# A change to a kernel

A Trainium2 kernel in raw Bass for eight cores. Each change is traced through the code before it is run; then its result is given, and at the end why.

## The inputs

The reference program's inputs, by name, type and shape, before any split over the cores:

~~~text
x: float32 [8, 224, 512]
ctx_1024: float32 [8, 750, 512]
L0_attn_Wq: float32 [512, 512]
L0_attn_Wkv_short: float32 [512, 1024]
L0_attn_Wkv_long: float32 [512, 1024]
L0_attn_Wo: float32 [512, 512]
L0_attn_mix_weight: float32 []
L0_attn_decay_factor: float32 []
L0_xattn_Wq: float32 [512, 512]
L0_xattn_Wkv: float32 [1024, 512]
L0_xattn_Wo: float32 [512, 512]
L0_ffn_router_w: float32 [512, 4]
L0_ffn_router_b: float32 [4]
L0_ffn_wq: float32 [4, 512, 512]
L0_ffn_bq: float32 [4, 512]
L0_ffn_wk: float32 [4, 512, 512]
L0_ffn_bk: float32 [4, 512]
L0_ffn_wv: float32 [4, 512, 512]
L0_ffn_bv: float32 [4, 512]
L0_ffn_wo: float32 [4, 512, 512]
L0_ffn_bo: float32 [4, 512]
~~~

## The kernel

This version passes the check below. Parts that the changes do not touch are left out, as marked.

~~~python
from contextlib import ExitStack
import concourse.bass as bass
from concourse import mybir
ALU = mybir.AluOpType
ACT = mybir.ActivationFunctionType
AX = mybir.AxisListType
F32 = mybir.dt.float32
F32R = mybir.dt.float32r
CORES, L, D, H, E, C = 8, 224, 512, 16, 4, 750
HD = D // H
T = L // 2
QT = L // T
KC = D // 128
M = KC
R = 128 // HD
# ... lines 16 to 22 left out
NST = 2
NPV = 2
SPLIT_ROWS = 3 * HD
DMA = 16
class BankRing:
    def __init__(self, tiles, order, new_sem, name):
        self.tiles, self.at = tiles, {job: i for i, job in enumerate(order)}
# ... lines 30 to 43 left out
class Chain:
    def __init__(self, eng, sem):
        self.eng, self.sem, self.k = eng, sem, 0
    def add(self, ins):
# ... lines 48 to 65 left out
class Stage:
    def __init__(self, name, new_sem, passes, key_tiles, key_size, scale, slots, score_jobs, max_row, rows):
        self.passes, self.kt, self.ks, self.scale, self.slots = passes, key_tiles, key_size, scale, slots
        self.score_jobs, self.max_row, self.rows = score_jobs, max_row, rows
        self.tiles = passes * R * key_tiles
        self.pv_uses = 1 + passes * R
        def s(what):
            return new_sem(f"{name}_{what}")
        self.loaded = s("loaded")
        self.normed = s("normed")
        self.high_ready = s("high_ready")
        self.stack_ready = [s(f"stack_ready{r}") for r in range(R)]
        self.score_ready = s("score_ready")
        self.score_read = s("score_read")
        self.max_turned = s("max_turned")
        self.max_in_stack = s("max_in_stack")
        self.st_ready = s("st_ready")
        self.exp_done = s("exp_done")
        self.p_used = s("p_used")
        self.pv_free = s("pv_free")
        self.dve_chain = s("dve_chain")
        self.o_ready = s("o_ready")
# ... lines 88 to 91 left out
    for job in jobs:
# ... lines 93 to 97 left out
        for j, job in enumerate(jobs):
# ... lines 99 to 111 left out
        mm = pe.matmul(o, a, b, start=(i == 0), stop=(i == len(products) - 1))
    return mm
def pe_channels(pe, ring, job, j, w, xnt, tiles=range(2), half_way=None):
    for c in tiles:
# ... lines 116 to 118 left out
        mm = pe_products(pe, ring.bank(job)[:, c * L:(c + 1) * L],
                         [([part[:, k, m * 128:(m + 1) * 128] for part in w], [part[:, k, :] for part in xnt])
                          for k in range(KC)], half_way if c == 0 else None)
        if c == 1:
            mm.then_inc(ring.ready, 1)
def pe_values(pe, ring, job, t, w, src, size):
    take_bank(pe, ring, job)
    pe_products(pe, ring.bank(job)[0:size, :],
                [([part[:, k, t * size:(t + 1) * size] for part in src], [part[:, k, :] for part in w])
                 for k in range(KC)]).then_inc(ring.ready, 1)
# ... lines 129 to 131 left out
def pe_take_scores(pe, g, n, k):
    if k == 0:
        pe.wait_ge(g.exp_done, n * g.tiles + NST)
    elif k >= NST:
        pe.wait_ge(g.score_read, n * g.score_jobs + (k - NST + 1))
def pe_scores(pe, g, st, n, p, r, j, q_stack, k_stack, rows, decay):
    job = (p * R + r) * (M // 2) + j
    pe_take_scores(pe, g, n, job)
    for a in range(2):
        for q in range(QT):
            o = st[job % NST][0:T, a, q * L:(q + 1) * L]
            mm = pe.matmul(o, q_stack[0:rows, r, 2 * j + a, q * T:(q + 1) * T], k_stack[0:rows, r, 2 * j + a, :],
# ... lines 144 to 147 left out
def pe_turn_maxima(pe, g, n, pv, neg_max, ident):
    pe.wait_ge(g.score_read, (n + 1) * g.score_jobs)
    pe.wait_ge(g.pv_free, n * g.pv_uses + 1)
    for p in range(g.passes):
        for q in range(QT):
            mm = pe.transpose(pv[0][0:H, p * L + q * T:p * L + (q + 1) * T], neg_max[:, p, q, :], ident[0:T, 0:T])
    mm.then_inc(g.max_turned, 1)
def pe_value_products(pe, g, bank, r, t, ones, v, p, with_sums=True):
    for sums in range(1 + with_sums):
        for m in range(M):
            head = R * m + r
            left = ones[0:g.ks, :] if sums else v[0:g.ks, t, head * HD:(head + 1) * HD]
# ... lines 160 to 166 stand in the diff
        if i >= NST:
            fill(i - NST)
        pe.wait_ge(g.exp_done, n * g.tiles + (i + 1))
        if i < g.tiles:
            p, r, t = tiles[i]
            for m in range(M):
                o = st[i % NST][0:g.ks, m // 2, (m % 2) * L:(m % 2 + 1) * L]
                mm = pe.matmul(o, k_stacks[p][0:g.rows[p], r, m, t * g.ks:(t + 1) * g.ks],
                               q_stack[0:g.rows[p], r, m, :], start=True, stop=not decays[p])
# ... lines 176 to 187 stand in the diff
    for r in range(R):
        group_done(q, r)
        mm = pe.matmul(ring.bank(job)[0:T, 0:D // 2], o[:, r, q * T:(q + 1) * T], w[:, r, columns(h)],
                       start=(r == 0), stop=(r == R - 1))
# ... lines 192 to 204 left out
    return slice(h * (D // 2), (h + 1) * (D // 2))
def halves_of_rows():
    return [slice(q, q + 1) for q in range(QT)]
def act_transposed(act, ring, job, j, xnt):
# ... lines 209 to 220 stand in the diff
        c.normalised += 1
        dve.bn_aggr(c.mean_var[:, q, :], c.stats[:, q, 0:groups, :].rearrange("p g s -> p (g s)")
                    ).then_inc(c.root_in, 1)
    veps, root, inv, rstd, step = (t[:, rows] for t in (c.veps, c.root, c.inv, c.rstd, c.step))
    dve.wait_ge(c.root_in, c.normalised)
    chain.add(dve.tensor_scalar(veps, c.mean_var[:, rows, 1], EPS, None, ALU.add))
    dve.wait_ge(c.root_out, c.normalised)
    chain.link(dve.reciprocal(inv, root))
    for q in range(rows.start, rows.stop):
        chain.add(dve.scalar_tensor_tensor(out=c.step[:, q:q + 1], in0=c.inv[:, q:q + 1], scalar=c.veps[:, q:q + 1],
                                           in1=c.inv[:, q:q + 1], op0=ALU.mult, op1=ALU.mult))
    chain.wait()
    chain.link(dve.tensor_scalar(step, step, -0.5, 1.5, ALU.mult, ALU.add))
# ... lines 234 to 238 left out
def dve_maxima(dve, g, st, n, p, r, j, neg_max):
    job = (p * R + r) * (M // 2) + j
    dve.wait_ge(g.score_ready, n * g.score_jobs + (job + 1))
    dve.tensor_reduce(neg_max[:, p, :, M * r + 2 * j:M * r + 2 * j + 2], st[job % NST][0:T, :, 0:2 * L]
                      .rearrange("p a (q n) -> p q a n", q=QT), AX.X, ALU.max, negate=True
                      ).then_inc(g.score_read, 1)
def dve_max_rows(dve, g, n, pv, max_row):
    dve.wait_ge(g.max_turned, n + 1)
    dve.tensor_copy(max_row[:, 0:g.passes, :].rearrange("h p n -> h (p n)"), pv[0][0:H, 0:g.passes * L]
                    ).then_inc(g.pv_free, 1)
def dve_residual(dve, normed, chain, ring, stage, c):
    for q, rows in enumerate(halves_of_rows()):
        for h in range(2):
            job, part = f"{stage}.out{2 * q + h}", c.x_sb[:, q, columns(h)]
            wait_done(dve, ring, job)
            dve.tensor_tensor(part, part, ring.bank(job)[0:T, 0:D // 2], ALU.add).then_inc(ring.freed(job), 1)
            wait_read(dve, ring, job)
            chain.add(dve.bn_stats(c.stats[:, q, h, :], part))
# ... lines 257 to 263 stand in the diff
            group = p * R + r
# ... lines 265 to 270 stand in the diff
                                     in1=bank[:, 0:L], op0=ALU.mult, op1=ALU.mult).then_inc(g.pv_free, 1)
            dve.wait_ge(g.pv_free, 3 + group)
            if p:
                o_chain.link(dve.tensor_tensor(o, o, weighted[:], ALU.add))
def dve_norm_split(dve, g, n, chain, o_chain, pv, recip, weighted, o_split, ahead_of):
    for r in range(R):
        bank = pv[r % NPV]
        ahead_of(r)
        dve.wait_ge(g.p_used, n * g.tiles + ((r + 1) * g.kt + g.slots))
        spans = [slice(0, L)] if r < R - 1 else [slice(q * T, (q + 1) * T) for q in range(QT)]
        for span in spans:
            high, low = o_split[:, 0, r, span], o_split[:, 1, r, span]
            chain.link(dve.reciprocal(recip[:, span], bank[:, L:2 * L][:, span]))
            dve.tensor_tensor(high, recip[:, span], bank[:, span], ALU.mult)
            product = dve.tensor_tensor(weighted[:, span], recip[:, span], bank[:, span], ALU.mult)
# ... lines 286 to 290 left out
            o_chain.link(dve.tensor_tensor(low, weighted[:, span], high.bitcast(F32), ALU.subtract))
def load_max_rows(eng, g, n, q_stack, max_row):
    eng.wait_ge(g.pv_free, n * g.pv_uses + 2)
    for p in range(g.passes):
        row = g.max_row + p
        eng.dma_start(q_stack[row:row + 1, :, :, :].rearrange("o r m n -> o (r m) n").bitcast(F32),
                      max_row[:, p, :].bitcast(F32)).then_inc(g.max_in_stack, DMA)
def load_stack(eng, ready, r, stack, high, low, high_blocks, low_block):
    src = slice(HD * r, HD * (r + 1))
    for block in high_blocks:
        eng.dma_start(stack[HD * block:HD * (block + 1), r, :, :].bitcast(F32), high[src, :, :].bitcast(F32)
                      ).then_inc(ready, DMA)
    eng.dma_start(stack[HD * low_block:HD * (low_block + 1), r, :, :].bitcast(F32), low[src, :, :].bitcast(F32)
# ... lines 304 to 315 left out
class Common:
    def __init__(self, nc, ctx):
        def sb(name, shape, dt=F32):
            return ctx.enter_context(nc.sbuf_tensor(name, shape, dt))
        self.bank_pair = ctx.enter_context(nc.psum_tensor("bank", [128, NA, 512], F32))
        self.bank = [self.bank_pair[:, i, :] for i in range(NA)]
        self.st_all = ctx.enter_context(nc.psum_tensor("st", [128, 2 * NST, 512], F32))
        self.st = [self.st_all[:, 2 * i:2 * i + 2, :] for i in range(NST)]
        self.pv = [ctx.enter_context(nc.psum_tensor(f"pv{i}", [128, 512], F32)) for i in range(NPV)]
# ... lines 325 to 338 left out
        self.router_w, self.router_bias = sb("router_w", [128, KC, E]), sb("router_bias", [T, E])
# ... lines 340 to 342 left out
        self.new_sem = lambda name: ctx.enter_context(nc.semaphore(name))
# ... lines 344 to 346 left out
        self.ones = sb("ones", [128, HD])
# ... lines 348 to 350 left out
        with ExitStack() as raw_scope:
            self.w = raw_scope.enter_context(nc.sbuf_tensor("w", [128, 5, KC, D], F32))
        self.w_split = sb("w_split", [128, 5, KC, D], F32R)
        self.raw_loaded = [ctx.enter_context(nc.semaphore(f"raw_loaded{i}")) for i in range(RAWS)]
        with ExitStack() as first_scope:
            self.w_first = [first_scope.enter_context(nc.sbuf_tensor(f"w_first_{half}", [128, KC, D], F32R))
                            for half in ("high", "low")]
def attentions(nc, c, x_in, a_weights, mix, decay, dist_in, ident_in, ctx_in, x_weights, cos_in, sin_in, rot_in,
               e_weights, router_w, router_b, value_bias):
    with ExitStack() as ctx:
        def sb(name, shape, dt=F32, scope=ctx):
            return scope.enter_context(nc.sbuf_tensor(name, shape, dt))
        new_sem = c.new_sem
        def outs(stage):
            return [f"{stage}.out{i}" for i in range(2 * QT)]
        names_a = ("q", "ks", "kl")
        split_a = [f"a.{name}{j}" for name in names_a for j in range(2)]
        values_a = [f"a.{name}{q}" for name in ("vs", "vl") for q in range(QT)]
        along_scores = ["x.k0", "x.k1", "x.rk0", "x.k2", "x.rk1", "x.k3", "x.rk2", "x.k4"]
        at_turn = ["x.rk3", "x.k5"]
        along_tiles = {0: ["x.rk4", "x.k6"], 2: ["x.rk5", "x.k7"], 4: ["x.rk6"], 6: ["x.rk7"]}
# ... lines 372 to 374 left out
        order = (["a.xnt0", "a.xnt1"] + split_a + values_a + along_scores + at_turn
                 + [job for jobs in along_tiles.values() for job in jobs] + at_join + outs("a") + at_norm
                 + ["x.xnt0", "x.xnt1"] + queries_x + ["x.rq0", "x.rq1"] + at_stack
                 + along_x + ["x.max0"] + outs("x"))
        turned = [job for job in order if job[:3] in ("x.r",) or job[2] == "r"]
# ... lines 380 to 386 stand in the diff
        x_loaded = [new_sem(f"a_x_loaded{q}") for q in range(QT)]
        knobs_loaded, dist_loaded = new_sem("a_knobs_loaded"), new_sem("a_dist_loaded")
        a_w_loaded = {name: new_sem(f"a_w_loaded_{name}") for name in ("q", "ks", "vs", "kl", "vl", "out")}
        x_w_loaded = {name: new_sem(f"x_w_loaded_{name}") for name in ("q", "k", "v", "out")}
        ctx_loaded = new_sem("x_ctx_loaded")
# ... lines 392 to 403 left out
        summed = new_sem("x_summed")
# ... lines 405 to 410 left out
        with ExitStack() as raw_scope:
            ctx_raw = sb("x_ctx", [128, KC, C], F32, raw_scope)
        ctx_low = sb("x_ctx_low", [128, KC, C], F32R)
# ... lines 414 to 416 left out
        q_stack = sb("q_stack", [128, R, M, L], F32R)
        o_sb = sb("o", [128, R, L])
        xnt_rot = sb("xnt_rot", [128, KC * L])
        xnt = xnt_rot[:].rearrange("p (k n) -> p k n", k=KC)
        sin_part = xnt_rot[:].rearrange("p (s n) -> p s n", s=2)
        recip, weighted = sb("recip", [128, L]), sb("weighted", [128, L])
# ... lines 423 to 425 left out
        knobs, alpha = sb("a_knobs", [128, 2]), sb("a_alpha", [128, 2])
        slope, slope_high, is_flat = sb("a_slope", [128, 1]), sb("a_slope_high", [128, 1], F32R), sb("a_is_flat", [128, 1])
        key_scale, exp_scale = sb("a_key_scale", [128, 1]), sb("a_exp_scale", [128, 1])
        with ExitStack() as early_scope:
            w_halves = [[sb(f"a_w_{half}{i}", [128, KC, D], F32R, early_scope) for half in ("high", "low")]
# ... lines 431 to 437 stand in the diff
            high = {name: sb(f"a_{name}_high", [128, M, L], F32R, self_scope) for name in names_a}
# ... lines 439 to 444 stand in the diff
        k_stack = sb("x_k_stack", [128, R, M, C], F32R)
        a_w = {name: w[:, i, :, :] for i, name in enumerate(("q", "ks", "kl", "out"))} | {
            name: w_values[name][:] for name in w_values}
        x_w = {name: w[:, i, :, :] for name, i in (("k", 4), ("q", 0), ("v", 1), ("out", 2))}
        x_high, x_low = ({name: c.w_split[:, i, :, :] for name, i in places}
                         for places in ((("k", 2), ("v", 4)), (("k", 4), ("v", 1))))
        split_weights = ["ks", "kl", "vs", "vl"]
        a_w_parts = {name: w_halves[i % 2] for i, name in enumerate(split_weights)}
        split_behind = {None: "ks", "a.q1": "kl", "a.ks1": "vs", "a.kl1": "vl"}
        decays = [(diagonal, distances), None]
# ... lines 455 to 458 left out
        p_x, pair_space = spaces[:x.slots], spaces[x.slots:x.slots + 2]
        x_pairs = x.tiles // 2 - 1
# ... lines 461 to 474 left out
        def steps_of(job):
            return [(job, k) for k in range(1 if job[2] == "r" else KC)]
        def spread(jobs, places):
            steps = [step for job in jobs for step in steps_of(job)]
            return [steps[i * len(steps) // places:(i + 1) * len(steps) // places] for i in range(places)]
        beside_a = spread(along_scores, jobs_a)
# ... lines 481 to 485 left out
        for i in range(R * group_tiles):
            x_order.append(("tile", i))
            left = jobs_x - first_mixed
            jobs = [("job", first_mixed + k) for k in range(i * left // mixed_tiles, (i + 1) * left // mixed_tiles)
# ... lines 490 to 492 left out
            issued = first_mixed + min(i + 1, mixed_tiles) * left // mixed_tiles
# ... lines 494 to 498 left out
        spare = NST
        def job_slot(k):
            return k % NST if k < first_mixed else (spare if (k - first_mixed) % 2 else NST - 1)
# ... lines 502 to 509 left out
        def _(sp):
# ... lines 511 to 528 left out
            for p in range(2):
                row = a.max_row + p
                load(k_stacks[p][row:row + 1, :, :, :].rearrange("o r m n -> o (r m) n").bitcast(F32),
                     one_row[:, 0:L].unsqueeze(1).broadcast_to([1, R * M, L]), a_rows_set)
            wait_read(sp, ring, "a.ks1")
            for r in range(R):
                load_stack(sp, a.stack_ready[r], r, q_stack, high["q"], low["q"], *Q_BLOCKS)
                load_stack(sp, a.stack_ready[r], r, k_stacks[0], high["ks"], low["ks"], *K_BLOCKS)
            sp.wait_ge(long_ready[R - 1], DMA * long_loads)
            load(a_w["out"], a_weights["out"], a_w_loaded["out"])
            load_max_rows(sp, a, 0, q_stack, max_row)
# ... lines 540 to 545 left out
            sp.wait_ge(a.p_used, a.tiles + a.slots)
# ... lines 547 to 549 left out
            sp.wait_ge(low_ready, len(context_keys))
# ... lines 551 to 553 left out
            for r in range(R):
                load_stack(sp, x.stack_ready[r], r, q_stack, q_high, q_raw, *Q_BLOCKS)
            for r in range(R):
# ... lines 557 to 560 left out
                sp.dma_start(q_stack[x.max_row:x.max_row + 1, r, :, :].bitcast(F32),
# ... lines 562 to 566 left out
        def _(pool):
            pool.memset(c.eps[:], EPS).then_inc(c.eps_set, 1)
            pool.memset(c.nothing[:], 0.0).then_inc(c.nothing_set, 1)
            pool.memset(c.ones[:], 1.0).then_inc(constants_set, 1)
            pool.memset(one_row[:], 1.0).then_inc(constants_set, 1)
            pool.wait_ge(constants_set, 2)
            pool.memset(k_stacks[1][SPLIT_ROWS:SPLIT_ROWS + 1, :, :, :].bitcast(F32), 0.0
# ... lines 574 to 576 left out
            for r in range(R):
                load_stack(pool, long_ready[r], r, k_stacks[1], high["kl"], low["kl"], *K_BLOCKS)
# ... lines 579 to 582 left out
                pool.tensor_tensor(raw, raw, cos_j, ALU.mult).then_inc(cos_ready, 1)
            def split_sum(job):
                raw, high_part, _, _, _ = rotated(job)
                done = turned.index(job) + 1
                pool.wait_ge(summed, done)
# ... lines 588 to 599 stand in the diff
            for job in turned_queries:
                cosines(job)
            for i in range(2 * x_pairs):
                r, t = divmod(i, group_tiles)
                if t == 0:
                    continue
                total, p_i = pair_space[r % len(pair_space)][0:CK], p_x[i % x.slots][0:CK]
                pool.wait_ge(x.exp_done, 2 * (i + 1))
# ... lines 608 to 611 left out
                pool.tensor_tensor(total, p_x[(i - 1) % x.slots][0:CK] if t == 1 else total, p_i, ALU.add
                                   ).then_inc(pair_added, 1)
        @block.scalar
        def _(act):
            act.sem_inc(a.exp_done, NST)
            def evacuate(job):
# ... lines 618 to 623 left out
                if stage == "a" and what in names_a:
                    if what == "ks":
                        act.wait_ge(bias_ready, 1)
                    act.activation(high[what][:, 2 * j:2 * j + 2, :].rearrange("p c n -> p (c n)"),
                                   bank[:, 0:2 * L], ACT.Identity,
                                   scale=key_scale[:, 0:1] if what == "ks" else 1.0).then_inc(a.high_ready, 1)
                    return
                if stage == "a":
                    to, source = vs[what == "vl"][:, j, :], bank[0:T, :]
# ... lines 633 to 654 left out
            def round_context(tiles):
                for k in tiles:
                    act.copy(ctx_high[:, k, :], ctx_raw[:, k, :]).then_inc(ctx_rounded, 1)
            for job in split_a:
                evacuate(job)
                round_behind(job)
                if job == "a.kl0":
                    act.wait_ge(x_w_loaded["k"], DMA)
                    act.wait_ge(a_w_split, split_weights.index("kl") + 1)
# ... lines 664 to 674 left out
            act.activation(alpha[:, 0:1], knobs[:, 0:1], ACT.Exp, scale=-1.0).then_inc(mix_in, 1)
            evacuate_all(along_scores + at_turn)
            def behind_exps(i):
                evacuate_all(along_tiles.get(i - NST, ()))
                k, rest = divmod(i - 7, 2)
# ... lines 680 to 687 stand in the diff
            evacuate_all(at_norm)
            act.wait_ge(summed, len(context_keys))
            evacuate_all(["x.xnt0", "x.xnt1"] + queries_x)
            for job in turned_queries:
                raw, high_part, _, _, _ = rotated(job)
                act.wait_ge(summed, turned.index(job) + 1)
# ... lines 694 to 697 left out
            for i in range(x.tiles):
                act.wait_ge(x.p_used, i + 1)
                if 0 <= i - x.slots < 2 * x_pairs:
                    act.wait_ge(pair_added, x_adds(i - x.slots))
                p_banks, st_banks = (p_x[i % x.slots][0:CK].rearrange("p (a b) n -> p a (b n)", a=2),
                                     c.st[tile_slot(i)][0:CK, :, 0:2 * L])
                if i < mixed_tiles:
                    for h in range(2):
                        act.wait_ge(x.st_ready, 2 * i + h + 1)
                        act.activation(p_banks[:, h, :], st_banks[:, h, :], ACT.Exp, scale=x.scale
                                       ).then_inc(x.exp_done, 1)
                else:
                    act.wait_ge(x.st_ready, 2 * (i + 1))
                    act.activation(p_banks, st_banks, ACT.Exp, scale=x.scale).then_inc(x.exp_done, 2)
                if i in first_weight_at:
                    k = first_weight_at.index(i)
# ... lines 714 to 717 left out
        def _(dve):
            chain = Chain(dve, a.dve_chain)
            dve.sem_inc(a.pv_free, 1)
            def sin_half(job):
                j = turned.index(job)
                _, _, _, sin_j, size = rotated(job)
                wait_done(dve, ring, job)
                if j >= 2:
                    dve.wait_ge(summed, j - 1)
                dve.tensor_tensor(blocks(sin_part[:, j % 2, 0:size], job), blocks(ring.bank(job)[:, 0:size], job),
                                  sin_j, ALU.mult).then_inc(ring.freed(job), 1)
            def rotate(job):
                j = turned.index(job)
# ... lines 731 to 733 left out
                dve.tensor_tensor(raw, raw, blocks(sin_part[:, j % 2, 0:size], job), ALU.add).then_inc(summed, 1)
# ... lines 735 to 739 left out
            for q in range(QT):
                dve.wait_ge(x_loaded[q], DMA)
                chain.add(dve.bn_stats(c.stats[:, q, 0, :], c.x_sb[:, q, :]))
# ... lines 743 to 745 left out
            def prepare_bias():
# ... lines 747 to 752 left out
                chain.link(dve.tensor_tensor(slope[:], slope[:], is_flat[:], ALU.add))
                chain.link(dve.reciprocal(exp_scale[:], slope[:]))
                chain.link(dve.tensor_tensor(exp_scale[:], exp_scale[:], key_scale[:], ALU.mult))
                chain.link(dve.tensor_copy(key_scale[:], exp_scale[:]))
                chain.link(dve.reciprocal(exp_scale[:], key_scale[:]))
                dve.tensor_scalar(exp_scale[:], exp_scale[:], a.scale, None, ALU.mult).then_inc(bias_ready, 1)
# ... lines 759 to 763 left out
            def split_behind_job(job):
                if job in split_behind:
                    name = split_behind[job]
                    high_part, low_part = a_w_parts[name]
                    dve.wait_ge(a_w_rounded, split_weights.index(name) + 1)
# ... lines 769 to 774 left out
            for i, job in enumerate(split_a):
                name, part = job[2:-1], slice(2 * int(job[-1]), 2 * int(job[-1]) + 2)
                dve.wait_ge(a.high_ready, i + 1)
                dve.scalar_tensor_tensor(
                    out=low[name][:, part, :].rearrange("p c n -> p (c n)"), in0=ring.bank(job)[:, 0:2 * L],
                    scalar=key_scale[:, 0:1] if name == "ks" else 1.0,
# ... lines 781 to 789 left out
            for k in range(KC):
# ... lines 791 to 793 left out
            fed = [[job for job, _ in steps if job in turned] for steps in beside_a]
            for i in range(jobs_a):
                dve_maxima(dve, a, c.st, 0, i // (R * M // 2), i // (M // 2) % R, i % (M // 2), c.neg_max)
# ... lines 797 to 800 left out
            dve_max_rows(dve, a, 0, c.pv, max_row)
            dve.wait_ge(mix_in, 1)
            chain.link(dve.tensor_scalar(alpha[:, 0:1], alpha[:, 0:1], 1.0, None, ALU.add))
            chain.link(dve.reciprocal(alpha[:, 0:1], alpha[:, 0:1]))
            chain.link(dve.tensor_scalar(alpha[:, 1:2], alpha[:, 0:1], -1.0, 1.0, ALU.mult, ALU.add))
            for job in fed[-2]:
                rotate(job)
            rotate_all(fed[-1] + at_turn)
            def rotations(group):
# ... lines 810 to 816 stand in the diff
            for job in turned_queries:
                rotate(job)
            for i, job in enumerate(turned_queries):
                raw, high_part, _, _, _ = rotated(job)
                dve.wait_ge(q_high_ready, i + 1)
                dve.tensor_tensor(raw, raw, high_part.bitcast(F32), ALU.subtract).then_inc(q_low_ready, 1)
            def invert(group, span):
                if group < R - 1:
                    dve.wait_ge(sums_taken, group + 1)
                else:
                    dve.wait_ge(x.p_used, x.tiles + x.slots)
                if group:
                    dve.wait_ge(x.pv_free, group)
                dve.reciprocal(recip[:, span], c.pv[group % NPV][:, L:2 * L][:, span]).then_inc(x.o_ready, 1)
            def divide(group):
                dve.wait_ge(x.o_ready, len(halves) * (group + 1))
                dve.tensor_tensor(o_sb[:, group, :], recip[:], c.pv[group % NPV][:, 0:L], ALU.mult
# ... lines 834 to 860 left out
            for q, half in enumerate(halves):
                invert(R - 1, half)
                dve.wait_ge(x.o_ready, len(halves) * (R - 1) + (q + 1))
                dve.tensor_tensor(o_sb[:, R - 1, half], recip[:, half], c.pv[(R - 1) % NPV][:, half], ALU.mult
# ... lines 865 to 867 left out
        def _(pe):
            pe.sem_inc(a.p_used, a.slots)
            pe.sem_inc(x.p_used, x.slots)
# ... lines 871 to 876 left out
            def step(job, k):
                j, bank = int(job[-1]), ring.bank(job)
                if k == 0:
                    if job == "x.k0":
                        pe.wait_ge(ctx_split, KC)
                        pe.wait_ge(x_w_split["k"], 1)
                    if job == "x.v0":
                        pe.wait_ge(x_w_split["v"], KC)
# ... lines 885 to 897 left out
                elif job[2] == "k":
                    m, part = j // 2, slice((j % 2) * HALF, (j % 2 + 1) * HALF)
                    m, part = j // 2, slice((j % 2) * (C - CHUNK), (j % 2) * (C - CHUNK) + CHUNK)
                    last = k == KC - 1
# ... lines 902 to 904 left out
                else:
                    last = k == KC - 1
# ... lines 907 to 911 left out
            def steps(jobs):
                for job in jobs:
                    for _, k in steps_of(job):
                        step(job, k)
            def idle(bank, products):
                pe_keep_busy(pe, c, bank, products)
            def tokens(g, stage, between, behind):
                pe_transpose(pe, ring, [f"{stage}.xnt{j}" for j in range(2)], g.normed, c.xn, c.ident,
                             lambda: idle(c.pv[0], between))
                idle(c.pv[0], behind)
# ... lines 922 to 926 left out
            for job in split_a:
# ... lines 928 to 931 left out
                else:
                    pe.wait_ge(xnt_split, 1)
                    pe.wait_ge(a_w_split, split_weights.index(name) + 1)
                    pe_channels(pe, ring, job, j, a_w_parts[name], xnt_parts)
            for job in values_a:
                name, j = job[2:-1], int(job[-1])
                pe.wait_ge(a_w_split, split_weights.index(name) + 1)
                pe_values(pe, ring, job, j, a_w_parts[name], xnt_parts, T)
            pe.wait_ge(bias_ready, 3)
            for i in range(jobs_a):
# ... lines 942 to 944 left out
                pe_scores(pe, a, c.st, 0, p, r, j, q_stack, k_stacks[p], SPLIT_ROWS, decays[p])
                for job, k in beside_a[i]:
                    step(job, k)
            pe_turn_maxima(pe, a, 0, c.pv, c.neg_max, c.ident)
# ... lines 949 to 956 stand in the diff
                for h in range(2):
                    pe_output_part(pe, ring, "a", q, h, a_w["out"], o_sb,
                                   lambda q, r: pe.wait_ge(a.o_ready, r + 1))
            steps(at_norm)
            idle(c.pv[0], 3)
# ... lines 962 to 965 left out
            steps(turned_queries + at_stack)
            idle(c.pv[0], 6)
            def score_job(k):
# ... lines 969 to 974 left out
                if job_slot(k) == spare:
                    for job in along_x[-1], "x.max0":
                        wait_read(pe, ring, job)
                    done = [i for what, i in x_order[:x_order.index(("job", k))] if what == "turn" and i]
                    if done:
                        pe.wait_ge(turn_read, done[-1])
                for h in range(2):
                    mm = pe.matmul(job_banks(k)[0:T, h, 0:CHUNK],
                                   q_stack[0:SPLIT_ROWS, r, m, q * T:(q + 1) * T],
                                   k_stack[0:SPLIT_ROWS, r, m, h * (C - CHUNK):h * (C - CHUNK) + CHUNK],
# ... lines 985 to 988 left out
            def turn(r):
# ... lines 990 to 992 left out
                else:
                    issued = [k for what, k in x_order[:x_order.index(("turn", r))] if what == "job"]
# ... lines 995 to 1001 left out
            def score_tile(i):
                r, t = divmod(i, group_tiles)
                if i == 0:
                    idle(c.pv[0], 6)
# ... lines 1006 to 1009 left out
                elif i == mixed_tiles:
                    pe.wait_ge(x.score_read, slot_user(NST - 1, jobs_x) + 1)
                elif i > mixed_tiles:
                    pe.wait_ge(x.exp_done, 2 * (i - 1))
                for m in range(M):
                    if 0 < i < mixed_tiles and m % 2 == 0:
                        pe.wait_ge(x.exp_done, 2 * (i - 1) + m // 2 + 1)
# ... lines 1017 to 1021 left out
            def value_tile(i):
                r, t = divmod(i, group_tiles)
                pe.wait_ge(x.exp_done, 2 * (i + 1))
# ... lines 1025 to 1027 left out
            def sum_tiles(r):
                pe.wait_ge(pair_added, x_adds(min((r + 1) * group_tiles, 2 * x_pairs) - 1))
                for m in range(M):
                    mm = pe.matmul(c.pv[r % NPV][HD * m:HD * (m + 1), L:2 * L], c.ones[0:CK, :],
                                   pair_space[r % len(pair_space)][0:CK, m, :], start=False, stop=(r < R - 1),
                                   skip_group_check=True)
# ... lines 1034 to 1074 left out
def experts(nc, c, weights, bq_in, bk_in, bo_in, out):
    with ExitStack() as ctx:
        def sb(name, shape, dt=F32):
            return ctx.enter_context(nc.sbuf_tensor(f"e_{name}", shape, dt))
        def new_sem(name):
            return c.new_sem(f"e_{name}")
# ... lines 1081 to 1083 left out
        slots = 3
        scale = 0.5
# ... lines 1086 to 1110 left out
        st_ready, exp_done, p_used = new_sem("st_ready"), new_sem("exp_done"), new_sem("p_used")
# ... lines 1112 to 1120 left out
        p_sb = sb("p", [128, slots, R, 2, L])
        o_split = sb("o_split", [128, 2, 2, M, L], F32R)
        recip = sb("recip", [128, L])
# ... lines 1124 to 1173 left out
        def _(act):
# ... lines 1175 to 1199 left out
            def exps(e, i):
                n = turns * e + i
                act.wait_ge(st_ready, n + 1)
                if n >= slots:
                    act.wait_ge(p_used, 2 * (n - slots + 1))
                act.activation(p_sb[0:T, n % slots].rearrange("p r a n -> p r (a n)"), c.st_all[0:T, :, 0:2 * L],
                               ACT.Exp, bias=mask[:, e, i % QT:i % QT + 1], scale=scale).then_inc(exp_done, 1)
            for b in range(2):
                act.wait_ge(c.turned, b + 1)
                act.copy(halves_of_banks(xnt[:, 0, :, :])[:, b, :], c.st[0][:, b, 0:2 * L]).then_inc(split_high, 1)
            round_weight(0, 1)
            for b in range(2):
                act.wait_ge(split, b + 1)
                act.copy(halves_of_banks(raw[:])[:, b, :], c.st[0][:, b, 0:2 * L]).then_inc(raw_ready, 1)
# ... lines 1214 to 1255 left out
        def _(dve):
# ... lines 1257 to 1268 left out
            for q in range(QT):
                ins = dve.tensor_tensor(logits[:, :, q:q + 1], c.pv[1][0:T, q * E:(q + 1) * E].unsqueeze(2),
# ... lines 1271 to 1305 left out
            def max_rows(e, pair):
                dve.wait_ge(max_turned, pairs * e + pair + 1)
                dve.tensor_copy(max_row[:, pair, :], c.pv[0][:, 0:L]).then_inc(max_copied, 1)
# ... lines 1309 to 1314 left out
            def add_output(e, q):
# ... lines 1316 to 1319 left out
                dve.scalar_tensor_tensor(out=c.x_sb[:, q, :], in0=ring.bank(job)[0:T, :],
                                         scalar=gate[:, e, q:q + 1], in1=c.x_sb[:, q, :],
                                         op0=ALU.mult, op1=ALU.add).then_inc(ring.freed(job), 1)
            def divide(e, m):
                bank = c.pv[m % NPV]
                high, low = o_split[:, e % 2, 0, m, :], o_split[:, e % 2, 1, m, :]
                pair, a = divmod(m, 2)
                dve.wait_ge(p_used, 2 * (turns * e + QT * (pair + 1) - 1) + a + 1)
# ... lines 1328 to 1332 left out
            def divide_last(k):
# ... lines 1334 to 1336 left out
                dve.wait_ge(p_used, 2 * (turns * last + QT * (pair + 1) - 1) + a + 1)
# ... lines 1338 to 1342 left out
            dve.tensor_copy(gate_rows[:].rearrange("e q n -> e (q n)"), c.pv[1][0:E, 0:L]).then_inc(gates_copied, 1)
# ... lines 1344 to 1371 left out
        def _(pe):
# ... lines 1373 to 1377 left out
            def wait_weight(e, i):
                if (e, i) != (0, 0):
                    pe.wait_ge(w_ready, WEIGHT_ORDER.index((e, i)))
            def do(job):
# ... lines 1382 to 1388 left out
                wait_weight(e, ["q", "k", "v", "out"].index(what))
# ... lines 1390 to 1396 left out
            def scores(e, j):
                pair, q = divmod(j, QT)
                n = turns * e + j
                if j == 0:
# ... lines 1401 to 1404 left out
                    if e:
                        pe.wait_ge(exp_done, n)
                else:
                    pe.wait_ge(score_read, n)
                for a in range(2):
                    m = 2 * pair + a
                    for r in range(R):
                        pe.matmul(c.st_all[0:T, r, a * L:(a + 1) * L],
                                  qk["q"][rows_of(r), e % 2, m, q * T:(q + 1) * T],
                                  qk["k"][rows_of(r), e % 2, m, :], start=(a == 0), stop=False,
                                  skip_group_check=True)
# ... lines 1416 to 1431 left out
            def score_tile(e, i):
# ... lines 1433 to 1437 left out
                else:
                    pe.wait_ge(exp_done, n)
                if t == 0 and pair:
                    pe.wait_ge(max_copied, pairs * (e + 1))
                for a in range(2):
                    m = 2 * pair + a
                    for r in range(R):
                        pe.matmul(c.st_all[0:T, r, a * L:(a + 1) * L],
                                  qk["k"][rows_of(r), e % 2, m, t * T:(t + 1) * T],
                                  qk["q"][rows_of(r), e % 2, m, :], start=(a == 0), stop=False,
                                  skip_group_check=True)
                for a in range(2):
                    for r in range(R):
                        mm = pe.matmul(c.st_all[0:T, r, a * L:(a + 1) * L], picks[rows_of(r), 2 * pair + a, :],
                                       max_row[rows_of(r), pair, :], start=False, stop=True,
                                       skip_group_check=True)
                mm.then_inc(st_ready, 1)
            def value_tile(e, i):
# ... lines 1456 to 1461 left out
                pe.wait_ge(exp_done, n + 1)
                for a in range(2):
                    m = 2 * pair + a
                    g = M * e + m
                    if t == 0 and e == last and pair:
                        pe.wait_ge(last_divided, m - NPV + 1)
                    elif t == 0 and g >= NPV:
                        pe.wait_ge(o_ready, g - NPV + 1)
                    for sums in range(2):
                        for r in range(R):
                            head = R * m + r
                            left = c.ones[0:T, :] if sums else v[:, e % 2, t, head * HD:(head + 1) * HD]
# ... lines 1474 to 1476 left out
                    mm.then_inc(p_used, 1)
# ... lines 1478 to 1573 left out
def kernel(**inputs):
# ... lines 1575 to 1586 left out
    def get(name):
        return np.asarray(inputs[name])
# ... lines 1589 to 1639 left out
~~~

## The check

Each version is built for the chip and then run in the instruction-level simulator with its race detector on. The run must end, and the outputs must be finite and agree with the reference within bounds. A version can fail by a data race, a semaphore race, a deadlock, NaN or inf, wrong values, a read of memory that it has not written, or a refusal by the build. The simulator fills memory that was never written with NaN and refuses most reads of bytes that still belong to an earlier tile.

## Change 1, to the kernel above

~~~diff
--- before.py
+++ after.py
@@ -160,7 +160,7 @@
             mm = pe.matmul(bank[HD * m:HD * (m + 1), sums * L:(sums + 1) * L], left, p[0:g.ks, m, :],
                            start=(t == 0 and not sums), stop=(t == g.kt - 1), skip_group_check=True)
     mm.then_inc(g.p_used, 1)
-def pe_attend(pe, g, n, st, pv, ones, q_stack, k_stacks, vs, p_sb, decays, fill):
+def pe_attend(pe, g, n, st, pv, ones, q_stack, k_stacks, vs, p_tiles, decays, fill, groups_added, added, summed):
     pe.wait_ge(g.max_in_stack, DMA * g.passes * (n + 1))
     tiles = [(p, r, t) for p in range(g.passes) for r in range(R) for t in range(g.kt)]
     for i in range(g.tiles + NST):
@@ -176,12 +176,22 @@
                 if decays[p]:
                     mm = attention_bias(decays[p], o, pe, t)
             mm.then_inc(g.st_ready, 1)
+        if i >= 2 * NST and i % NST == 0:
+            group = (i - 2 * NST) // g.kt
+            if group < groups_added:
+                pe.wait_ge(added, group + 1)
+                for m in range(M):
+                    mm = pe.matmul(pv[group % NPV][HD * m:HD * (m + 1), L:2 * L], ones[0:g.ks, :],
+                                   p_tiles[(i - 2 * NST) % g.slots][0:g.ks, m, :], start=False, stop=True,
+                                   skip_group_check=True)
+                mm.then_inc(summed, 1)
         if i >= NST:
-            p, r, t = tiles[i - NST]
-            group = p * R + r
+            pas, r, t = tiles[i - NST]
+            group = pas * R + r
             if t == 0:
                 pe.wait_ge(g.pv_free, n * g.pv_uses + max(2, group + 1))
-            pe_value_products(pe, g, pv[group % NPV], r, t, ones, vs[p], p_sb[:, (i - NST) % g.slots, :, :])
+            pe_value_products(pe, g, pv[group % NPV], r, t, ones, vs[pas], p_tiles[(i - NST) % g.slots],
+                              group >= groups_added)
 def pe_output_part(pe, ring, stage, q, h, w, o, group_done):
     job = f"{stage}.out{2 * q + h}"
     take_bank(pe, ring, job)
@@ -209,12 +219,15 @@
     wait_done(act, ring, job)
     act.copy(xnt[:, 2 * j:2 * j + 2, :].rearrange("p c n -> p (c n)"), ring.bank(job)[:, 0:2 * L]
              ).then_inc(ring.freed(job), 1)
-def act_exps(act, g, n, st, p_sb, scale_of, behind):
+def act_exps(act, g, n, st, p, scale_of, behind, groups_added, added, summed):
     for i in range(g.tiles):
         behind(i)
         act.wait_ge(g.st_ready, n * g.tiles + (i + 1))
         act.wait_ge(g.p_used, n * g.tiles + (i + 1))
-        act.activation(p_sb[0:g.ks, i % g.slots, :, :].rearrange("p (a b) n -> p a (b n)", a=2),
+        group = (i - g.slots) // g.kt
+        if 0 <= group < groups_added:
+            act.wait_ge(added if i % g.kt else summed, group + 1)
+        act.activation(p[i % g.slots][0:g.ks].rearrange("p (a b) n -> p a (b n)", a=2),
                        st[i % NST][0:g.ks, :, 0:2 * L], ACT.Exp, scale=scale_of(i)).then_inc(g.exp_done, 1)
 def dve_scale_rows(dve, chain, c, rows, groups):
     for q in range(rows.start, rows.stop):
@@ -257,7 +270,7 @@
         chain.wait()
         dve_scale_rows(dve, chain, c, rows, 2)
         dve_norm_rows(dve, normed, c, rows)
-def dve_norm_groups(dve, g, chain, pv, recip, weighted, o_sb, factors, ahead_of):
+def dve_norm_groups(dve, g, chain, pv, recip, weighted, o_sb, factors, ahead_of, groups_added, summed):
     o_chain = Chain(dve, g.o_ready)
     for p in range(g.passes):
         for r in range(R):
@@ -265,6 +278,8 @@
             bank = pv[group % NPV]
             ahead_of(group)
             dve.wait_ge(g.p_used, (group + 1) * g.kt + g.slots)
+            if group < groups_added:
+                dve.wait_ge(summed, group + 1)
             chain.link(dve.reciprocal(recip[:], bank[:, L:2 * L]))
             o = o_sb[:, r, :]
             dve.scalar_tensor_tensor(out=weighted[:] if p else o, in0=recip[:], scalar=factors[p],
@@ -380,7 +395,7 @@
         context_keys, turned_queries = ([job for job in turned if job[3] == what] for what in "kq")
         ring = BankRing(c.bank, order, new_sem, "ax")
         jobs_a, jobs_x = 2 * R * M // 2, H * QT
-        a = Stage("a", new_sem, 2, QT, T, float(HD) ** -0.5, 3, jobs_a, SPLIT_ROWS, [SPLIT_ROWS + 1, SPLIT_ROWS + 2])
+        a = Stage("a", new_sem, 2, QT, T, float(HD) ** -0.5, 4, jobs_a, SPLIT_ROWS, [SPLIT_ROWS + 1, SPLIT_ROWS + 2])
         x = Stage("x", new_sem, 1, CKT, CK, 1.0, 4, jobs_x, SPLIT_ROWS, [SPLIT_ROWS + 1])
         a_loads, long_loads, x_loads = 6, 3, 6
         long_ready = [new_sem(f"a_long_ready{r}") for r in range(R)]
@@ -431,7 +446,9 @@
                         for i in range(2)]
             xnt_parts = [sb(f"a_xnt_{half}", [128, KC, L], F32R, early_scope) for half in ("high", "low")]
         cos, sin = sb("x_cos", [128, C]), sb("x_sin", [128, C])
-        p_sb = sb("p", [128, a.slots, M, L])
+        p_sb = sb("p", [128, a.slots - 1, M, L])
+        a_groups = a.tiles // a.kt - 1
+        a_added, a_summed = new_sem("a_pair_added"), new_sem("a_pair_summed")
         k_raw, k_high = sb("x_k_raw", [128, M, C]), sb("x_k_high", [128, M, C], F32R)
         with ExitStack() as self_scope:
             w_values = {name: sb(f"a_w_{name}", [128, KC, D], F32, self_scope) for name in ("vs", "vl")}
@@ -439,6 +456,7 @@
             low = {name: sb(f"a_{name}_low", [128, M, L], F32R, self_scope) for name in names_a}
             k_stacks = [sb(f"a_k_stack{p}", [128, R, M, L], F32R, self_scope) for p in range(2)]
             vs = [sb(f"a_v{p}", [T, QT, D], F32, self_scope) for p in range(2)]
+        p_a = [p_sb[:, i, :, :] for i in range(a.slots - 1)] + [low["q"][:].bitcast(F32)]
         ctx_high = sb("x_ctx_high", [128, KC, C], F32R)
         v = sb("x_v", [CK, CKT, D])
         q_high = sb("x_q_high", [128, M, L], F32R)
@@ -588,12 +606,25 @@
                 pool.tensor_copy(high_part, raw).then_inc(x.high_ready, 1)
                 pool.wait_ge(x.high_ready, done)
                 pool.tensor_tensor(raw, raw, high_part.bitcast(F32), ALU.subtract).then_inc(low_ready, 1)
+            def add_pair(group):
+                i = a.kt * group
+                pool.wait_ge(a.exp_done, NST + i + a.kt)
+                pool.wait_ge(a.p_used, a.slots + i + 1)
+                first, second = (p_a[(i + t) % a.slots][0:T] for t in range(a.kt))
+                pool.tensor_tensor(first, first, second, ALU.add).then_inc(a_added, 1)
             cosines(context_keys[0])
             for job, following in zip(context_keys, context_keys[1:] + [None]):
+                if following == context_keys[-1]:
+                    add_pair(0)
                 if following:
                     cosines(following)
+                else:
+                    add_pair(1)
                 split_sum(job)
+            for group in range(2, a_groups - KC):
+                add_pair(group)
             for k in range(KC):
+                add_pair(a_groups - KC + k)
                 pool.wait_ge(x_w_rounded["v"], k + 1)
                 pool.tensor_tensor(x_low["v"][:, k, :], x_w["v"][:, k, :], x_high["v"][:, k, :].bitcast(F32),
                                    ALU.subtract).then_inc(x_w_split["v"], 1)
@@ -680,8 +711,8 @@
                 if 0 <= k < KC and not rest:
                     act.wait_ge(x_w_loaded["v"], DMA)
                     act.copy(x_high["v"][:, k, :], x_w["v"][:, k, :]).then_inc(x_w_rounded["v"], 1)
-            act_exps(act, a, 0, c.st, p_sb, lambda i: exp_scale[0:T, 0:1] if i < a.tiles // 2 else a.scale,
-                     behind_exps)
+            act_exps(act, a, 0, c.st, p_a, lambda i: exp_scale[0:T, 0:1] if i < a.tiles // 2 else a.scale,
+                     behind_exps, a_groups, a_added, a_summed)
             evacuate_all(at_join)
             act_roots(act, c, halves_of_rows())
             act.activation(table_fetched[:], c.ident[0:T, 0:1], ACT.Exp)
@@ -810,7 +841,8 @@
                 for tile, jobs in along_tiles.items():
                     if tile // a.kt == group:
                         rotate_all(jobs)
-            dve_norm_groups(dve, a, chain, c.pv, recip, weighted, o_sb, (alpha[:, 0:1], alpha[:, 1:2]), rotations)
+            dve_norm_groups(dve, a, chain, c.pv, recip, weighted, o_sb, (alpha[:, 0:1], alpha[:, 1:2]), rotations,
+                            a_groups, a_summed)
             dve_residual(dve, x.normed, chain, ring, "a", c)
             for job in turned_queries:
                 sin_half(job)
@@ -949,8 +981,8 @@
             steps(at_turn)
             pe.wait_ge(constants_set, 3)
             pe.wait_ge(a_rows_set, 2 * DMA)
-            pe_attend(pe, a, 0, c.st, c.pv, c.ones, q_stack, k_stacks, vs, p_sb, decays,
-                      lambda i: steps(along_tiles.get(i, ())))
+            pe_attend(pe, a, 0, c.st, c.pv, c.ones, q_stack, k_stacks, vs, p_a, decays,
+                      lambda i: steps(along_tiles.get(i, ())), a_groups, a_added, a_summed)
             steps(at_join)
             pe.wait_ge(a_w_loaded["out"], DMA)
             for q in range(QT):
~~~

### Trace

1. The hunks in order.
 - `pe_attend`: new parameters. The ones-matmul for groups below `groups_added` moves out of the value products into one matmul set per group, reading a tile of `p_tiles` into `pv[group % NPV]` columns L:2L. It waits on `added` and increments `summed`.
 - `act_exps`: a list of p tiles, with a wait on `added` or `summed` before a slot is reused.
 - `dve_norm_groups`: a wait on `summed` before the reciprocal.
 - `Stage("a", ...)`: slots 3 to 4.
 - Allocation: `p_sb` keeps 3 slots (`a.slots - 1`); `a_groups`, `a_added` and `a_summed` are new; `p_a` takes `low["q"]` as its fourth slot.
 - Pool: `add_pair`, placed among the context-key work and the v split.
 - ACT, DVE and PE call sites: the new arguments.

2. Constants: H=16, HD=32, R=4, M=4, T=112, QT=2. Stage a has kt=2, 2·4·2 = 16 tiles and 8 groups. `a_groups = 16 // 2 - 1` = 7, so only group 7 keeps its in-line sums. `range(1 + with_sums)` with a bool gives 1 or 2 trips.

3. PSUM bits. Are the late sums added onto stale data? Tile 2g starts group g with `start=(t == 0 and not sums)` on quadrant m. The Trainium skill's PSUM page says such a matmul clears the bits of the whole bank on that quadrant, and that a later matmul without it overwrites where the bit is clear. Sums for group g come at i = 4+2g. Group g's value products are at i = 2g+2 and 2g+3, and the next start in that bank (group g+2) is at i = 2g+6. So columns L:2L have clear bits and are overwritten once. For group 7 the in-line sums at t=0 overwrite and those at t=1 add. This closes.

4. Slot reuse. Tile i takes slot i % 4, previously tile i-4. ACT waits `p_used >= i+1`. With the initial 4, tile 4 needs 5, which is the value product of tile 0. Even i additionally waits `summed` for group (i-4)//2, since the even tile holds the pair sum that PE reads. Odd i waits `added`, since Pool reads the odd tile. For tile 4: `summed >= 1`; tile 5: `added >= 1`; tile 15: group 5, `added >= 6`. This closes.

5. `add_pair(g)` takes `first = p_a[(2g) % 4]` and `second = p_a[(2g+1) % 4]`. It waits `exp_done >= 2+2g+2`; with the initial 2, that is the exps of tiles 2g and 2g+1. It also waits `p_used >= 4+2g+1`, so the value product of tile 2g has read `first` before Pool overwrites it. The operands are SBUF fp32 and legal for GpSimd.

6. `low["q"]` as fourth slot. It is [128, 4, 224] in 4-byte elements, the shape of one p slot. Its last reader in the printed lines is the DMA `load_stack(sp, a.stack_ready[r], r, q_stack, high["q"], low["q"], ...)`. The PE wait on `stack_ready` lies in left-out lines, so that ordering cannot be shown here. Later tensors over `self_scope` bytes: the k_stack loads have a preceding `sp.wait_ge(a.p_used, a.tiles + a.slots)` in the printed order. That value, 20, comes after the group-6 sums (i=16), as the last value product is at i=17, and PE matmuls complete in program order. No fault is visible here.

7. Now the cross-engine order. Pool's program is one in-order queue, so where does `add_pair(0)` stand? The key jobs are `x.rk0` to `x.rk7`. The loop pairs are (rk0,rk1), (rk1,rk2), ..., (rk5,rk6), (rk6,rk7), (rk7,None). The line `if following == context_keys[-1]: add_pair(0)` fires at (rk6,rk7). The trip before it, (rk5,rk6), runs `cosines(rk6)` and `split_sum(rk5)`. So Pool must finish `split_sum(rk5)` before issuing `add_pair(0)`.

8. What does `split_sum(rk5)` need? It has `done = turned.index(job) + 1` and `pool.wait_ge(summed, done)`, with `summed` here the semaphore `x_summed`. In `order`, the turned key jobs run rk0, rk1, rk2 (along_scores), rk3 (at_turn), rk4, rk5, rk6, rk7 (along_tiles). So `done` is 6. The printed increment is DVE's `rotate`, one per job.

9. When does DVE reach `rotate(rk5)`? `along_tiles` has rk5 under tile 2, and `rotations(group)` runs a tile's jobs when `tile // a.kt == group`, so 2 // 2 = group 1. `ahead_of(group)` is called at the head of each group in `dve_norm_groups`. Earlier calls cover only `fed[...] + at_turn` (rk0 to rk3) and group 0 (rk4). So `x_summed` can be only 5 until DVE leaves group 0.

10. Can DVE leave group 0? After `ahead_of(0)` it waits `g.p_used >= 2 + 4`, then the new lines `if group < groups_added: dve.wait_ge(summed, group + 1)`, that is `a_summed >= 1`. The sole increment of `a_summed` is PE's `mm.then_inc(summed, 1)`. For group 0 that is at i=4, behind `pe.wait_ge(added, group + 1)`, that is `a_added >= 1`. The sole increment of `a_added` is the tensor_tensor in `add_pair`, whose first call is `add_pair(0)`.

11. Does anything break the loop? Pool at `split_sum(rk5)` (or earlier) waits for DVE's sixth rotation. DVE stands in group 0 on `a_summed >= 1`. PE stands at i=4 on `a_added >= 1`. Pool has not reached `add_pair(0)`. No semaphore here has a printed initial increment: the `sem_inc` lines touch only `exp_done`, `p_used` and `pv_free`. The PE job rk5 itself is available (fill(2) runs at i=4, before the sums), but DVE's queue is in order and cannot reach its rotation.

12. A second link on the same cycle: rk6 is under tile 4, so `fill(4)` runs at PE i=6, after the i=4 wait. `cosines(rk6)` also stands before `add_pair(0)` and would wait for that job if its left-out lines wait for its bank. The cycle of step 11 does not need this.

13. Before the stop, ACT has exps 0 to 3 free to run and waits at tile 4 on `a_summed >= 1`. It joins the same stall and adds no release. The later placements (`add_pair(1)` after the last cosines, group 2 ahead of the v split, groups 3 to 6 beside it) are never reached.

14. Weighing: the PSUM clearing and p-slot accounting hold. Some ordering behind `low["q"]` rests on left-out lines. The cycle Pool `split_sum(rk5)` → DVE rotation in group 1 → `a_summed` → PE sums of group 0 → `a_added` → Pool `add_pair(0)` is fixed by program order and holds on every schedule. The forecast is that the kernel hangs in stage a near tile 4.

Verdict before the run: it deadlocks (chance of passing: 4 in 100).

### Result

The version deadlocked.

~~~text
DeadlockException: Deadlock detected!
simulate(): machine quiescent with 46 timeline(s) still parked — deadlock:
  core 0 I-1014: parked on SemWait { wait: SyncWait { sync_type: semaphore, id: 198, ant_name: Some("a_pair_summed"), wait_mode: sem_ge_imm, wait_value: Some(1), wait_reg: None }, receive_overhead_ns: 7 }
  core 0 I-107: parked on SemWait { wait: SyncWait { sync_type: semaphore, id: 131, ant_name: Some("a_p_used"), wait_mode: sem_ge_imm, wait_value: Some(20), wait_reg: None }, receive_overhead_ns: 0 }
  core 0 I-2101: parked on SemWait { wait: SyncWait { sync_type: semaphore, id: 197, ant_name: Some("a_pair_added"), wait_mode: sem_ge_imm, wait_value: Some(1), wait_reg: None }, receive_overhead_ns: 29 }
[cut]
~~~

## Trying a fix

Steps 7 to 11 found this fault. `a_pair_summed` at 1 is the wait the new sums bring, `a_pair_added` at 1 is PE's before the sums of group 0, and `a_p_used` at 20 is SP's wait for the stage's end. The message is cut after three waits. Pool has to issue each `add_pair` before the context job that depends on it.

~~~diff
--- before.py
+++ after.py
@@ -615,13 +615,9 @@
             cosines(context_keys[0])
             for job, following in zip(context_keys, context_keys[1:] + [None]):
-                if following == context_keys[-1]:
-                    add_pair(0)
+                if job in context_keys[-3:]:
+                    add_pair(context_keys[-3:].index(job))
                 if following:
                     cosines(following)
-                else:
-                    add_pair(1)
                 split_sum(job)
-            for group in range(2, a_groups - KC):
-                add_pair(group)
             for k in range(KC):
                 add_pair(a_groups - KC + k)
~~~

Pair 0 now precedes the cosines of rk6 and the split of rk5, pair 1 those of rk7 and rk6, and pair 2 the split of rk7. Their exps and value products need no later Pool work. Pairs 3 to 6 stay beside the v split, so seven calls remain for seven groups. The risks are left-out waits in `cosines` and the reuse of `low["q"]`, a possible race the deadlock hid. A pass is likely. Chance of passing: 84 in 100.

The patched version passed the check.

The run confirms that the three moved calls remove the cycle, with nothing that it hid showing in the simulator; the patched version was not run on a chip. It cures the fault: no wait is loosened, all seven pair sums stay, and each moved call stands in the trip whose later jobs depend on it. It gives up some freedom on Pool: the last three context keys' work now queues behind the adds. The three calls were not tested one by one. By the same reading, pair 1 stood behind the split of rk6 and pair 2 behind that of rk7, whose rotations come in DVE's groups 2 and 3, so each had a cycle of its own.

## Why change 1 failed

The deciding rule is the code's: each engine meets its waits in program order, so work queued behind a blocked wait cannot release it. Before the change DVE left group 0 on `g.p_used` alone, which needed nothing from Pool's pair sums, so the rotations of the later keys always came. The Trainium skill's page on debugging hangs names an unsatisfiable set of semaphore waits as a cause, so a chip would hang too (not run).

The trace in hindsight. The trace's forecast was right. Steps 7 to 11 decided it and hold: they set `add_pair(0)` behind `split_sum(rk5)`, found its need of a sixth rotation, and placed that rotation behind DVE's group 0 wait. The order in step 12 holds as well: PE issues rk6 only at i=6, so Pool likely stops one call earlier, in `cosines(rk6)`, whose waits are left out. Step 6 left open the `stack_ready` waits for `low["q"]`. The patched version keeps that fourth slot and passed, so the doubt did not become a fault in the simulator.

To carry over. When an in-order engine gets a new job that another engine waits for, check that nothing ahead of the job in its queue waits, directly or through a third engine, for work that is reached only after that job. Here that means following the Pool trip, the DVE group and the PE index as one chain.
